# A change to a kernel

A Trainium2 kernel in raw Bass. Each change is traced through the code before it is run; then its result is given, and at the end why.

## The inputs

The reference program's inputs, by name, type and shape:

~~~text
x: float32 [6250, 128]
src: int32 [200000]
dst: int32 [200000]
edge_type_32: int32 [200000]
edge_weight: float32 [200000]
edge_weight1: float32 [200000, 1]
L0_gnn_W1: float32 [128, 256]
L0_gnn_b1: float32 [128]
L0_gnn_W2: float32 [128, 256]
L0_gnn_b2: float32 [128]
L1_gnn_weight: float32 [8, 128, 128]
L1_gnn_w_comp: float32 [32, 8]
L1_gnn_bias_param: float32 [128]
~~~

## The kernel

This version passes the check below. Parts that the changes do not touch are left out, as marked.

~~~python
import numpy as np
import concourse.bass as bass
from concourse import mybir
from contextlib import ExitStack
P = 128
N, E, D = 6250, 200000, 128
RELS, BASES = 32, 8
NBLK = -(-N // P)
NPAD = NBLK * P
NFULL = N // P
NREST = N - NFULL * P
HI = NPAD // P
TBLK = 13
TILES = 1568
# ... lines 15 to 23 left out
BATCH = 16
RING1 = 32
BY_ACT = 8
BY_POOL = 5
ON_DVE = BATCH - BY_POOL
ROW_GROUPS = [range(0, 5), range(5, 11), range(11, 18), range(18, 25)]
BY_SIGN = ROW_GROUPS[2][0]
SPAN = 8
STEP_TILES = 10
UNIT_TILES = 5
PARTS_OF_STEP = [(0, UNIT_TILES), (UNIT_TILES, STEP_TILES)]
HELD_UNITS = 7
HELD = HELD_UNITS * UNIT_TILES
BASIS = BASES * SPAN
REGION = 398
CLASSES = 7
CLASS_BLOCKS = NBLK // CLASSES
CLASS_TILES = 60
PER = 4
ROUNDS_SORTED = CLASS_TILES // PER
GROUPS = CLASSES * ROUNDS_SORTED
SLOTS = CLASSES * CLASS_TILES * P
PAD_RUN = SLOTS // P // 2
WIDE = 42
WIDE_BASIS = BASES * WIDE
STEPS = (TILES - REGION) // STEP_TILES
# ... lines 50 to 59 left out
CHUNKS = []
for first, sizes, bank0 in PASSES:
# ... lines 62 to 71 left out
OUT_CHUNKS = [(at, min(OUT_BLOCKS, NBLK - at)) for at in range(0, NBLK, OUT_BLOCKS)]
BLOCK_TILES = E // N
LATEST = 20
EARLIEST = LATEST + 2 * STEP_TILES - 2
NODES_SORTED = REGION * P * N // E
# ... lines 77 to 83 stand in the diff
    return max(AHEAD_S * r - EARLY_S, 0) // P
def group_of(i):
    return i % CLASSES * ROUNDS_SORTED + i // CLASSES
def ended_in(b):
    if b == NBLK - 1:
        return STEPS - 1
    return -(-(BLOCK_TILES * (b + 1) + LATEST - REGION) // STEP_TILES) - 1
EVENTS = [(ended_in(b), "gathered", b) for b in range(FIRST_G, NBLK)]
# ... lines 92 to 98 left out
def consumed(n):
    step, ring, b = EVENTS[n]
    return "kept" if in_both(b) and ring == "gathered" else "joined" if in_both(b) else "rectified"
def reused(n):
    step, ring, b = EVENTS[n]
    return b + RING_BLOCKS <= (NBLK - 1 if ring == "gathered" else LAST_S)
def wraps(n):
    step, ring, b = EVENTS[n]
# ... lines 107 to 109 left out
def events_to(step, what):
    return len([n for n, event in enumerate(EVENTS) if event[0] <= step and what(n)])
CHUNK_DONE = [max(EVENTS[n][0] for n in range(len(EVENTS)) if EVENTS[n][2] // OUT_BLOCKS == c) + 1 for c in range(len(OUT_CHUNKS))]
OUT_ORDER = sorted(range(len(OUT_CHUNKS)), key=lambda c: (CHUNK_DONE[c], c))
OUT_AT = []
for c in OUT_ORDER:
    OUT_AT.append(max(CHUNK_DONE[c], OUT_AT[-1] + 3 if OUT_AT and CHUNK_DONE[c] < STEPS - 2 else CHUNK_DONE[c]))
BLOCK_ORDER = [n for n in range(len(EVENTS)) if consumed(n) != "kept"]
def rectified_through(c):
    return len([n for n in BLOCK_ORDER if n <= max(m for m in BLOCK_ORDER if EVENTS[m][2] // OUT_BLOCKS == c)])
UNITS = []
for step in range(STEPS):
    if step == 0:
        UNITS.append((0, "turn", 0))
    UNITS.append((step, "tile", 0))
    if step < GROUPS:
        UNITS += [(step, "wide", i) for i in range(PER)]
# ... lines 127 to 132 stand in the diff
    return 2 * k + min(k, TYPED)
def scatter_after(t):
    return FIRST_SCATTER + t * 8 // 11
def rows_until(half):
    return sum(PARTS_OF_STEP[n % 2][1] - PARTS_OF_STEP[n % 2][0] for n in range(half % HELD_UNITS, half + 1, HELD_UNITS))
def groups_to(step):
    return min(step + 1, GROUPS)
def marked_to(step):
    return 2 * (step + 1) + groups_to(step)
# ... lines 142 to 156 left out
RING = 16
# ... lines 158 to 161 left out
def regular(nc, flag, x, src, dst, etype, w, w1, lin1, b1, lin2, b2, Wrel, wcomp, brel, out):
    with ExitStack() as ctx:
        def sb(name, shape, dt=F32):
            return ctx.enter_context(nc.sbuf_tensor(name, shape, dt))
        def sem(name):
            return nc.alloc_semaphore(name=name)
# ... lines 168 to 176 left out
        XT = sb("XT", [P, NPAD])
# ... lines 178 to 182 left out
        ident = sb("ident", [P, P])
        ident_h = sb("ident_h", [P, P], F16)
        ones = sb("ones", [P, P])
# ... lines 186 to 194 left out
        rel_of = sb("rel_of", [P, 2])
# ... lines 196 to 244 left out
        RELT = [cut(19328, 512), h1_flat[:, 5632:6144]]
        ETB = [cut(20864 + j * 512, 512).bitcast(I32) for j in range(2)]
        G = cut(0, HELD * D).rearrange("p (t c) -> p t c", c=D)
# ... lines 248 to 250 left out
        C2 = [cut(10880 + j * PER * WIDE_BASIS, PER * WIDE_BASIS).rearrange("p (t b j) -> p t b j", b=BASES, j=WIDE) for j in range(2)]
        HALF_ST2 = CLASS_BLOCKS * PER * P // 2
        ST2 = [h1_flat[:, j * HALF_ST2:(j + 1) * HALF_ST2].bitcast(BF16).rearrange("p (k e) -> p k e", e=PER * P) for j in range(2)]
        GT = [unused[:, j * 512:(j + 1) * 512] for j in range(2)]
        G2 = [cut(17280 + j * PER * D, PER * D).rearrange("p (t c) -> p t c", c=D) for j in range(2)]
        HR2 = [h1_flat[:, 3584 + j * 512:4096 + j * 512] for j in range(2)]
        HY2 = [h1_flat[:, 4608 + j * 512:5120 + j * 512] for j in range(2)]
        HR_SORTED, HR_MIXED = cut(20352, 512), cut(19840, 512)
        PLACE = XT[:, 5368:5368 + STEP_TILES * SPAN].rearrange("p (t j) -> p t j", j=SPAN)
        ETB2 = [XT[:, 5504 + j * 64:5568 + j * 64].bitcast(F16) for j in range(2)]
        RELT2 = [XT[:, 5632 + j * P:5760 + j * P] for j in range(2)]
# ... lines 262 to 287 left out
        def bank(b, n=512, off=0):
            return PS[:, b * 512 + off:b * 512 + off + n]
# ... lines 290 to 350 left out
        s_y = sem("residual_added")
# ... lines 352 to 360 left out
        s_low = sem("x1_low_parts_made")
        s_zero = sem("rings_zeroed")
# ... lines 363 to 368 stand in the diff
        s_c = sem("matrix_made")
        s_gath = [sem(f"nodes_gathered{j}") for j in range(HELD_UNITS)]
        s_u = sem("basis_sums_made")
        s_turned = sem("sources_turned_copied")
        s_bp = sem("blocks_multiplied")
        s_addg = sem("gathered_sums_added")
        s_adds = sem("sorted_sums_added")
        s_freed = sem("ring_blocks_zeroed")
        s_kept = sem("gathered_parts_kept")
        s_join = sem("parts_joined")
        s_act = sem("messages_rectified")
        s_resid = [sem(f"residual_loaded{j}") for j in range(2)]
        s_ft = sem("messages_transposed")
        s_out = [sem(f"out_stored{j}") for j in range(2)]
        s_sortc = sem("sort_constants_made")
        s_pad = sem("slots_padded")
        s_r4 = sem("region_records_made")
        s_memb = sem("members_marked")
# ... lines 387 to 421 left out
        def messages_of(c):
            if OUT_CHUNKS[c][0] > LAST_S:
                return HR2[c % 2]
            return HR_MIXED if sum(OUT_CHUNKS[c]) > LAST_S + 1 else HR_SORTED
        def ring_block(ring, b):
            at = b % RING_BLOCKS * P
            return (SUMS_G if ring == "gathered" else SUMS_S)[:, :, at:at + P]
# ... lines 429 to 435 stand in the diff
        def _(sp):
            NATDi, NATD2i = NATD.bitcast(I32), NATD2.bitcast(I32)
# ... lines 438 to 464 left out
            for k in range(4):
                sp.dma_start(wcd[k * RELS:(k + 1) * RELS, k, :], wcomp).then_inc(s_small, 16)
# ... lines 467 to 493 left out
            def types_spread(s):
# ... lines 495 to 499 left out
                if s >= 2:
                    sp.wait_ge(s_rel, marked_to(s - 2))
                if s < GROUPS:
                    first = group_of(s) * PER * P
                    for c in range(PER):
                        sp.dma_start(ETB2[s % 2][c * RELS:(c + 1) * RELS, :], bass.AP(srel_d.tensor, first + c * P, [[0, RELS], [1, P]])).then_inc(s_etb2[s % 2], 16)
                for t in range(4):
# ... lines 507 to 509 left out
                    sp.dma_start(to[:, 0:n, :], bass.AP(etype.tensor, tile * P, [[0, RELS], [4 * P, n], [1, P]])).then_inc(s_etb[s % 2], 16)
                    if t + 4 * n < STEP_TILES and tile + 4 * n == WHOLE:
                        sp.dma_start(to[:, n, 0:HALF_TILE], bass.AP(etype.tensor, WHOLE * P, [[0, RELS], [1, HALF_TILE]])).then_inc(s_etb[s % 2], 16)
# ... lines 513 to 516 left out
            def stored(m):
                at, nb = OUT_CHUNKS[OUT_ORDER[m]]
                sp.wait_ge(s_ln, len(CHUNKS) + m + 1)
                if at + nb <= NFULL:
                    sp.dma_start(rows(out, at, nb), HY2[m % 2][:, 0:nb * P].rearrange("p (b c) -> p b c", c=D)).then_inc(s_out[m % 2], 16)
                else:
                    sp.dma_start(out[NFULL * P:N, :], HY2[m % 2][0:NREST, 0:D]).then_inc(s_out[m % 2], 16)
# ... lines 524 to 531 left out
            def residual_loaded(m):
# ... lines 533 to 539 left out
                sp.dma_start(in_blocks(HY2[m % 2], nb), rows(x1_d, at, nb)).then_inc(s_resid[m % 2], 16)
            kept = loaded = 0
# ... lines 542 to 559 left out
        def _(pool):
# ... lines 561 to 567 left out
            nc.gpsimd.memset(ident[:], 1.0).then_inc(s_ident, 1)
# ... lines 569 to 631 left out
            kept = 0
# ... lines 633 to 652 left out
            for t in range(REGION, TILES):
                step, j = divmod(t - REGION, STEP_TILES)
                n, i = 2 * step + j // UNIT_TILES, j % UNIT_TILES
                if i == 0 and n >= HELD_UNITS:
                    half = n - HELD_UNITS
# ... lines 658 to 661 left out
        def _(act):
            act.wait_ge(s_heads, TBLK)
            for b in range(4):
                n = min(512, TBLK * P - b * 512)
                nc.scalar.activation(HEADS[:, b * 512:b * 512 + n], bank(b, n), ACT.Copy).then_inc(s_headc, 1)
            act.wait_ge(s_natw, 48)
            nc.scalar.activation(REC_of[:, 2, :], NATW.rearrange("p k c -> p (k c)"), ACT.Copy).then_inc(s_recw, 1)
# ... lines 669 to 677 left out
            for area in (NATS, NATE[:, 0:TYPED, :]):
                nc.scalar.activation(area, area.bitcast(I32), ACT.Copy).then_inc(s_natf, 1)
            act.wait_ge(s_wt, 1)
            nc.scalar.activation(WT_sb[:].rearrange("p a b -> p (a b)"), bank(7), ACT.Copy).then_inc(s_wtc, 1)
            def copied(k):
                n = windows_in(k)
                act.wait_ge(s_kt, k + 1)
                for j, t in enumerate((K1T, K2T, WWT)):
                    nc.scalar.activation(t[:, k * P:k * P + n], bank(6 + k % 2, n, j * P), ACT.Copy).then_inc(s_ktc, 1)
            def tiles(k):
                n = min(P, TILES - k * P)
                act.wait_ge(s_nt, k + 1)
                for j, t in ((0, SRC), (2, ET), (3, NORM)):
# ... lines 691 to 693 left out
                    nc.scalar.activation(t[:, k * P:k * P + m], bank(5, m, j * P), ACT.Copy).then_inc(s_ntc, 1)
            def weighted(n, q):
                if q == 0:
                    act.wait_ge(s_hot, n + 1)
                for i in (range(0, 4), range(4, BY_ACT))[q]:
                    v, r = n * BATCH + i, n % 2 * BATCH + i
                    nc.scalar.activation(S1[:, r, :], S1[:, r, :], ACT.Copy, scale=WWT[:, v:v + 1]).then_inc(s_wa, 1)
# ... lines 701 to 703 left out
            for k in range(WBLK):
                if k + 1 < WBLK:
                    copied(k + 1)
                for i in range(windows_in(k) // GROUP):
# ... lines 708 to 714 left out
                    nc.scalar.activation(ST[0:M1, n % 3, q * GROUP * P:(q + 1) * GROUP * P],
                                         PS[0:M1, q * GROUP * P:(q + 1) * GROUP * P], ACT.Copy).then_inc(s_ev, 1)
                    if i == 4 and k < TBLK:
                        tiles(k)
            def x_copied(c):
                n = min(4, NBLK - 4 * c) * P
                act.wait_ge(s_xt, c + 1)
                nc.scalar.activation(XT[:, c * 512:c * 512 + n], bank(7, n), ACT.Copy).then_inc(s_xtc, 1)
            for a, t in enumerate((SRC, LOC, ET, NORM)):
# ... lines 724 to 728 left out
                nc.scalar.activation(R4[:, :, a], t[:, 0:REGION], ACT.Copy).then_inc(s_r4, 1)
# ... lines 730 to 732 left out
            for h in PARTS:
                n = min(P, REGION - h * P)
                nc.scalar.activation(TOTALS[0:n, :, h], bank(7, CLASSES, 256 + h * CLASSES)[0:n, :], ACT.Copy).then_inc(s_totc, 1)
            for c, (at, nb, b) in enumerate(CHUNKS):
                n = nb * P
                act.wait_ge(s_hT, c + 1)
                nc.scalar.activation(XT[:, cols(at, nb)], bank(7, n), ACT.Relu, bias=bcol[:, 0:1]).then_inc(s_h1T, 1)
# ... lines 740 to 742 left out
                nc.scalar.activation(H1[:, at:at + nb, :].rearrange("p a b -> p (a b)"), bank(b, n), ACT.Copy).then_inc(s_h1, 1)
            def sorted_copied():
                act.wait_ge(s_tab2, 1)
                n = GROUPS * PER
                for t, at in ((LOC2, bank(7, n)), (NORM2, bank(0, n))):
                    nc.scalar.activation(t, at.rearrange("p (c q) -> p q c", c=PER), ACT.Copy).then_inc(s_sortcp, 1)
            def hidden(c):
# ... lines 750 to 753 left out
                nc.scalar.activation(HR[h][:, 0:n], bank(turned_bank(c), n), ACT.Relu, bias=bcol[:, 2:3]).then_inc(s_relu, 1)
            def squares(c):
# ... lines 756 to 758 left out
                for j in range(nb):
                    nc.scalar.activation(SQ[:, j * P:(j + 1) * P], bank(b, P, j * P), ACT.Square, accum_out=st[:, h, 0, j:j + 1]).then_inc(s_sq, 1)
                act.wait_ge(s_sq, at + nb)
                nc.scalar.activation(st[:, h, 1, 0:nb], st[:, h, 0, 0:nb], ACT.Sqrt).then_inc(s_nrm, 1)
            def deviation(c):
                nb, h = CHUNKS[c][1], c % 2
                act.wait_ge(s_var, c + 1)
                nc.scalar.activation(st[:, h, 3, 0:nb], mv[:, h, 0:nb, 1], ACT.Sqrt, bias=eps_ln[:, 0:1]).then_inc(s_std, 1)
            def applied(c):
# ... lines 768 to 770 left out
                for j in range(nb):
                    made = made_in(c)[:, j * P:(j + 1) * P]
                    last = nc.scalar.activation(made, made, ACT.Identity, scale=st[:, h, 4, j:j + 1], bias=st[:, h, 5, j:j + 1])
                last.then_inc(s_ln, 1)
            def halved(c):
                at, nb, b = CHUNKS[c]
                act.wait_ge(s_ln, c + 1)
                nc.scalar.activation(XS[:, at:at + nb, 0, :], in_blocks(made_in(c), nb), ACT.Copy).then_inc(s_high, 1)
                act.wait_ge(s_left, c + 1)
                nc.scalar.activation(XS[:, at:at + nb, 1, :], in_blocks(left_in(c), nb), ACT.Copy).then_inc(s_mid, 1)
            for p in range(4):
# ... lines 782 to 796 left out
                    if c < KEPT_CHUNK:
                        halved(c)
# ... lines 799 to 804 stand in the diff
                    act.wait_ge(s_c, 2 * (s - 1))
                    act.wait_ge(s_c2, groups_to(s - 2))
                n = (STEP_TILES + (PER if s < GROUPS else 0)) * BASES
                nc.scalar.activation(COEF[s % 2][:, 0:n], bank(7, n), ACT.Copy).then_inc(s_coefc, 1)
            def sources_copied(i):
                act.wait_ge(s_gs, i + 1)
                if i >= 2:
                    act.wait_ge(s_u, UNIT[i - 2, "turn", 0] + 1)
                nc.scalar.activation(GT[i % 2], bank(2), ACT.Copy).then_inc(s_gc, 1)
            def turned_copied(i):
                n = UNIT[i, "turn", 0]
# ... lines 816 to 822 stand in the diff
                if consumed(n) == "kept":
                    nc.scalar.activation(kept_part(b), product_at(), ACT.Copy).then_inc(s_kept, 1)
                else:
                    c = b // OUT_BLOCKS
                    earlier = [o for o in range(len(OUT_CHUNKS)) if o < c and messages_of(o) is messages_of(c)]
                    if earlier:
                        act.wait_ge(s_ft, OUT_ORDER.index(earlier[-1]) + 1)
                    to = messages_of(c)[:, b % OUT_BLOCKS * P:(b % OUT_BLOCKS + 1) * P]
                    if consumed(n) == "joined":
                        act.wait_ge(s_join, b - FIRST_G + 1)
                        nc.scalar.activation(to, kept_part(b), ACT.Relu, bias=bcol[:, 1:2]).then_inc(s_act, 1)
                    else:
                        nc.scalar.activation(to, product_at(), ACT.Relu, bias=bcol[:, 1:2]).then_inc(s_act, 1)
                if reused(n):
                    width = P + (SPAN if ring == "gathered" else WIDE) * wraps(n)
                    at = b % RING_BLOCKS * P
                    sums = (SUMS_G if ring == "gathered" else SUMS_S)[:, :, at:at + width]
                    nc.scalar.activation(sums, zero[:, 0:1].unsqueeze(2).to_broadcast([P, BASES, width]), ACT.Copy).then_inc(s_freed, 1)
            def rooted(m):
                at, nb = OUT_CHUNKS[OUT_ORDER[m]]
                h = m % 2
# ... lines 844 to 853 stand in the diff
                    halved(KEPT_CHUNK + s)
                for n in events_in(s - 1):
                    block_taken(n)
                for m in range(len(OUT_ORDER)):
                    if OUT_AT[m] == s - 1:
                        rooted(m)
                if s + 2 < GROUPS:
                    sources_copied(s + 2)
                if s + 2 < STEPS:
# ... lines 863 to 868 stand in the diff
            pe.wait_ge(s_ident, 2)
            for k in range(TBLK):
                pe.wait_ge(s_diag, k + 1)
                nc.tensor.matmul(bank(k // 4, P, k % 4 * P), ones[:], DIAG[:, k, :], start=True, stop=True).then_inc(s_heads, 1)
            pe.wait_ge(s_iota, 1)
            nc.tensor.matmul(bank(4, P), ident[:], iota[:], start=True, stop=True).then_inc(s_num, 1)
            pe.wait_ge(s_small, N_SMALL)
            for j in range(4):
                last = nc.tensor.transpose(bank(7, P, j * P), wtmp[:, j, :], ident[:])
# ... lines 878 to 932 left out
            def weight_sums(c):
# ... lines 934 to 941 left out
                nc.tensor.matmul(bank(7, nb * P), ones[:], ACC[p % 2][:, off:off + nb * P], start=True, stop=True).then_inc(s_rs, 1)
# ... lines 943 to 986 left out
            def sorted_transposed():
                pe.wait_ge(s_locn, 1)
                pe.wait_ge(s_sorted, 16)
                pe.wait_ge(s_y, PASS_CHUNKS[3][0])
# ... lines 991 to 995 left out
                nc.tensor.matmul(bank(7, 1, 500), ones[:], bad[:, 12:13], start=True, stop=True).then_inc(s_sortt, 1)
            for l in range(2):
                for p, (at, sizes, bank0) in enumerate(PASSES):
                    before = (l, p - 1) if p else (l - 1, 3)
                    for k in range(NBLK):
                        n = (l * 4 + p) * NBLK + k
                        pe.wait_ge(s_ld[n % 4], 16 * (n // 4 + 1))
                        if k == 0 and l * 4 + p >= 2:
# ... lines 1004 to 1006 left out
                            else:
                                pe.wait_ge(s_y, done - len(CHUNKS))
# ... lines 1009 to 1026 left out
                        if before[0] >= 0:
# ... lines 1028 to 1030 left out
                            if k % 4 == 0 and 1 <= k // 4 <= len(todo):
                                linear(before[0], todo[k // 4 - 1])
                            if k % 4 == 3 and 1 <= k // 4 <= len(todo):
                                turned(before[0], todo[k // 4 - 1])
# ... lines 1035 to 1038 left out
                    linear(1, c + 1)
                turned(1, c)
            def coefficients(s):
# ... lines 1042 to 1047 stand in the diff
                for q in range(-(-STEP_TILES // 4)):
                    k = min(4, STEP_TILES - 4 * q)
                    last = nc.tensor.matmul(bank(7, k * BASES, q * 4 * BASES), RELT[s % 2][0:k * RELS, q * P:(q + 1) * P],
                                            wcd[0:k * RELS, 0:k, :].rearrange("p a b -> p (a b)"), start=True, stop=True)
                last.then_inc(s_coef, 1)
            def sources(i, part):
# ... lines 1054 to 1057 left out
                first = group_of(i) // ROUNDS_SORTED * CLASS_BLOCKS
                begin, end = SOURCE_PARTS[part]
                pe.wait_ge(s_low, CHUNK_OF[first + end - 1] + 1)
                for j in range(begin, end):
                    for a, rows_part in enumerate((XS[:, first + j, 0, :], XS[:, first + j, 1, :], LOW[:, first + j, :])):
                        last = nc.tensor.matmul(bank(2), rows_part, ST2[i % 2][:, j, :],
                                                start=(j == 0 and a == 0), stop=(j == CLASS_BLOCKS - 1 and a == 2))
# ... lines 1065 to 1078 stand in the diff
                half = 2 * s + i
                pe.wait_ge(s_c, half + 1)
# ... lines 1081 to 1087 stand in the diff
                n = UNIT[i, "turn", 0]
# ... lines 1089 to 1113 stand in the diff
            def result_transposed(m):
# ... lines 1115 to 1123 stand in the diff
            coefficients(0)
            coefficients(1)
            for i in range(2):
                for part in range(len(SOURCE_PARTS)):
# ... lines 1128 to 1131 left out
            for s in range(OUT_AT[-1] + 1):
                if s < STEPS:
# ... lines 1134 to 1158 left out
        def _(dve):
            n_chain = [0]
            def link(ins):
                n_chain[0] += 1
                ins.then_inc(s_dve, 1)
                dve.wait_ge(s_dve, n_chain[0])
            nc.vector.memset(ones[:], 1.0).then_inc(s_const, 1)
# ... lines 1166 to 1171 left out
            for k in range(TBLK):
                nc.vector.tensor_scalar(DIAG[:, k, :], ident[:], hc[:, k:k + 1], None, ALU.mult).then_inc(s_diag, 1)
# ... lines 1174 to 1242 left out
            def batch(n):
                if n >= 2:
                    dve.wait_ge(s_bmm, (n - 1) * BATCH // GROUP)
                first = n % 2 * BATCH
                part, whole, rest = slice(first, first + ON_DVE), slice(first, first + BATCH), slice(first + BY_ACT, first + ON_DVE)
                nc.vector.tensor_tensor(S1[:, part, :], bank(4, M1).unsqueeze(1).to_broadcast([P, ON_DVE, M1]),
                                        each(K1T, n)[:, 0:ON_DVE, :].to_broadcast([P, ON_DVE, M1]), ALU.is_equal).then_inc(s_hot, 1)
                nc.vector.tensor_tensor(S2[:, whole, :], bank(4, P).unsqueeze(1).to_broadcast([P, BATCH, P]),
                                        each(K2T, n).to_broadcast([P, BATCH, P]), ALU.is_equal).then_inc(s_s2, 1)
# ... lines 1252 to 1314 left out
                nc.vector.tensor_tensor(SLOT, POS, SPILT, ALU.add).then_inc(s_pos, 1)
            def wide_places():
# ... lines 1317 to 1322 stand in the diff
                link(nc.vector.scalar_tensor_tensor(begun[:, 0:1], base_of[:, CLASSES - 1:CLASSES], -float(ROUNDS_SORTED), NODE[:, 0:1], ALU.mult, ALU.add))
                link(nc.vector.tensor_scalar(begun[:, 0:1], begun[:, 0:1], float(AHEAD_S), -float(EARLY_S), ALU.mult, ALU.add))
# ... lines 1325 to 1327 left out
                link(nc.vector.tensor_scalar(begun[:, 3:4], begun[:, 2:3], float(RING_NODES - WIDE), None, ALU.add))
# ... lines 1329 to 1353 left out
            def stats(h, nb, count, to, by_act=False):
# ... lines 1355 to 1364 left out
                for j in range(nb):
                    made = to[:, j * P:(j + 1) * P]
                    link(nc.vector.tensor_scalar(made, made, mv[:, h, j, 0:1], st[:, h, 4, j:j + 1], ALU.subtract, ALU.mult))
                dve.sem_inc(s_ln, 1)
            def finished(c):
# ... lines 1370 to 1378 left out
                dve.sem_inc(s_y, 1)
# ... lines 1380 to 1420 left out
                return t.unsqueeze(2).to_broadcast([P, k, n])
            def numbers(k, n):
# ... lines 1423 to 1438 stand in the diff
                link(nc.vector.tensor_tensor(PLACE, numbers(STEP_TILES, SPAN), spread(of_step(LOC, s), STEP_TILES, SPAN), ALU.is_equal))
                nc.vector.tensor_tensor(PLACE, PLACE, spread(of_step(NORM, s), STEP_TILES, SPAN), ALU.mult).then_inc(s_place, 1)
                dve.wait_ge(s_place, s + 1)
                dve.wait_ge(s_coefc, s + 1)
                coef = COEF[s % 2][:, 0:STEP_TILES * BASES].rearrange("p (t b) -> p t b", b=BASES)
                if s >= 2:
                    dve.wait_ge(s_u, UNIT[s - 2, "tile", 1] + 1)
                for first, end in PARTS_OF_STEP:
                    ks, n = slice(first, end), end - first
                    nc.vector.tensor_tensor(C[s % 2][:, ks, :, :], coef[:, ks, :].unsqueeze(3).to_broadcast([P, n, BASES, SPAN]),
                                            PLACE[:, ks, :].unsqueeze(2).to_broadcast([P, n, BASES, SPAN]), ALU.mult).then_inc(s_c, 1)
            def wide_matrix(i):
# ... lines 1451 to 1455 left out
                if i >= 2:
                    dve.wait_ge(s_u, UNIT[i - 2, "wide", PER - 1] + 1)
                dve.wait_ge(s_coefc, i + 1)
                coef = COEF[i % 2][:, STEP_TILES * BASES:(STEP_TILES + PER) * BASES].rearrange("p (t b) -> p t b", b=BASES)
                nc.vector.tensor_tensor(C2[i % 2], coef.unsqueeze(3).to_broadcast([P, PER, BASES, WIDE]),
                                        PLACE2.unsqueeze(2).to_broadcast([P, PER, BASES, WIDE]), ALU.mult).then_inc(s_c2, 1)
# ... lines 1462 to 1472 left out
            def tile_heads(s, i):
                first, end = PARTS_OF_STEP[i]
                return heads_loaded(table[0:1, REGION + s * STEP_TILES + first:REGION + s * STEP_TILES + end])
            def tile_added(s, i, j, base):
                n = UNIT[s, "tile", i]
                if j == 0:
                    dve.wait_ge(s_u, n + 1)
                count = added_tiles(s, i) - PARTS_OF_STEP[i][1] + PARTS_OF_STEP[i][0] + j
# ... lines 1481 to 1487 stand in the diff
                count = added_wide(i, c) - 1
# ... lines 1489 to 1495 stand in the diff
                step, ring, b = EVENTS[n]
                before = [m for m in events_in(step) if m < n and EVENTS[m][1] == ring and wraps(m)]
                if ring == "gathered":
                    dve.wait_ge(s_addg, added_after(step - 1, ring) + STEP_TILES + len(before))
                    nc.vector.tensor_tensor(SUMS_G[:, :, 0:SPAN], SUMS_G[:, :, 0:SPAN], SUMS_G[:, :, RING_NODES:RING_G], ALU.add).then_inc(s_addg, 1)
                else:
                    dve.wait_ge(s_adds, added_after(step - 1, ring) + PER + len(before))
                    nc.vector.tensor_tensor(SUMS_S[:, :, 0:WIDE], SUMS_S[:, :, 0:WIDE], SUMS_S[:, :, RING_NODES:RING_S], ALU.add).then_inc(s_adds, 1)
            def joined(n):
                step, ring, b = EVENTS[n]
                dve.wait_ge(s_bp, n + 1)
                dve.wait_ge(s_kept, b - FIRST_G + 1)
                nc.vector.tensor_tensor(kept_part(b), kept_part(b), product_at(), ALU.add).then_inc(s_join, 1)
            def summed(m):
                at, nb = OUT_CHUNKS[OUT_ORDER[m]]
# ... lines 1511 to 1517 stand in the diff
                for j in range(nb):
                    link(nc.vector.bn_aggr(mv[:, h, j, :], bn[:, h, j, :]))
                dve.sem_inc(s_var, 1)
            def normalized(m):
                at, nb = OUT_CHUNKS[OUT_ORDER[m]]
# ... lines 1523 to 1525 left out
                for j in range(nb):
                    made = HY2[h][:, j * P:(j + 1) * P]
                    link(nc.vector.tensor_scalar(made, made, mv[:, h, j, 0:1], st[:, h, 4, j:j + 1], ALU.subtract, ALU.mult))
# ... lines 1529 to 1544 stand in the diff
                if s < STEPS:
                    for j, base in enumerate(first):
# ... lines 1547 to 1554 stand in the diff
                if s < GROUPS:
                    wide_added(s, 0, wide[0])
                    wide_added(s, 1, wide[1])
                if s + 1 < GROUPS:
                    wide_matrix(s + 1)
                for n in events_in(s - 1):
                    if consumed(n) == "joined":
                        joined(n)
                for m in range(len(OUT_ORDER)):
                    if OUT_AT[m] == s - 2:
                        normalized(m)
                if s < STEPS:
# ... lines 1567 to 1569 left out
                    if s < GROUPS:
                        wide_added(s, 2, wide[2])
                        wide_added(s, 3, wide[3])
                    for j, base in enumerate(rest):
                        tile_added(s, 1, j, base)
                for n in events_in(s):
                    if wraps(n):
                        wrapped(n)
# ... lines 1578 to 1586 stand in the diff
    return not (isinstance(count, int) and count == 0)
def rounds(eng, n, step):
# ... lines 1589 to 1605 left out
        self.wide = self.bins + 1
# ... lines 1607 to 1619 left out
def general(nc, flag, x, src, dst, etype, w, w1, lin1, b1, lin2, b2, Wrel, wcomp, brel, out):
    with ExitStack() as ctx:
        def sb(name, shape, dt=F32):
            return ctx.enter_context(nc.sbuf_tensor("general_" + name, shape, dt))
        def sem(name):
            return ctx.enter_context(nc.semaphore("general_" + name))
# ... lines 1626 to 1639 left out
        G = sb("G", [P, RING, D + 1])
        sel = sb("sel", [P, RING, P])
        ident = sb("ident", [P, P])
# ... lines 1643 to 1645 left out
        ones = sb("ones", [P, P], F16)
# ... lines 1647 to 1672 left out
        bias = sb("bias", [1, 2, D])
# ... lines 1674 to 1702 left out
        def bank(b, n=512, off=0):
            return PS[:, b * 512 + off:b * 512 + off + n]
# ... lines 1705 to 1796 left out
                sp.dma_start(S[0][:, 0:RING, :], by_tile[:, 0:RING, :]).then_inc(srt[0]["first"], 16)
# ... lines 1798 to 1875 left out
        def _(act):
            with irregular(act):
# ... lines 1878 to 1969 left out
                def relations(i):
                    act.wait_ge(d["relT"], i + 1)
                    nc.scalar.activation(relT.rearrange("p a b -> p (a b)"), bank(0), ACT.Copy).then_inc(d["relTc"], 1)
# ... lines 1973 to 2007 left out
        def _(pe):
            with irregular(pe):
# ... lines 2010 to 2125 left out
                def relations(i):
                    pe.wait_ge(d["rel"], i + 1)
                    for q in range(4):
                        last = nc.tensor.matmul(bank(0, P, q * P), rel[:, q * QUART:(q + 1) * QUART, :].rearrange("p a b -> p (a b)"), ident_h[:], start=True, stop=True)
                    last.then_inc(d["relT"], 1)
# ... lines 2131 to 2173 left out
        def _(dve):
            with irregular(dve):
                n_chain = [0]
                def link(ins):
                    n_chain[0] += 1
                    ins.then_inc(s_dve, 1)
                    dve.wait_ge(s_dve, n_chain[0])
# ... lines 2181 to 2216 left out
                def starts(s):
                    st, d, L = SORTS[s], srt[s], SORTS[s].lanes
                    tiles, incl, ones_r, first = (tot[:, j, 0:st.bins] for j in range(4))
# ... lines 2220 to 2396 left out
                                nc.vector.tensor_tensor(a, a, sums(t), ALU.add).then_inc(d["add"][q], 1)
# ... lines 2398 to 2448 left out
                def relations(i):
                    dve.wait_ge(d["rec"][0], i + (1 + R0[2]))
                    nc.vector.tensor_tensor(rel, numbers(RELS), spread(rringf[:, :, 3], RELS), ALU.is_equal).then_inc(d["rel"], 1)
# ... lines 2452 to 2478 left out
                        nc.vector.tensor_tensor(a, a, bank(6 + t // HALF, DWIN, t % HALF * DWIN), ALU.add).then_inc(d["add"][q], 1)
# ... lines 2480 to 2490 left out
                def joined(i):
# ... lines 2492 to 2529 left out
~~~

## The check

Each version is built for the chip and then run in the instruction-level simulator with its race detector on. The run must end, and the outputs must be finite and agree with the reference within bounds. A version can fail by a data race, a semaphore race, a deadlock, NaN or inf, wrong values, a read of memory that it has not written, or a refusal by the build. The simulator fills memory that was never written with NaN and refuses most reads of bytes that still belong to an earlier tile.

## Change 1, to the kernel above

~~~diff
--- before.py
+++ after.py
@@ -77,7 +77,8 @@
 FIRST_G = (NODES_SORTED - 64) // P
 LAST_S = (NODES_SORTED + 64) // P
 AHEAD_S, EARLY_S = 112, 116
-UNIT_BANKS = [0, 1, 5, 6]
+UNIT_BANKS = [0, 1, 3, 4, 5, 6]
+RING_BANKS = len(UNIT_BANKS)
 KEPT_CHUNK = 10
 SOURCE_PARTS = [(0, 3), (3, 5), (5, CLASS_BLOCKS)]
 def sorted_begun(r):
@@ -127,6 +128,8 @@
     UNITS.append((step, "tile", 1))
     if step + 1 < GROUPS:
         UNITS.append((step + 1, "turn", 0))
+    UNITS += [(step, "result", m) for m in range(len(OUT_AT)) if OUT_AT[m] == step]
+UNITS += [(step, "result", m) for step in range(STEPS, OUT_AT[-1] + 1) for m in range(len(OUT_AT)) if OUT_AT[m] == step]
 UNIT = {u: n for n, u in enumerate(UNITS)}
 TYPED = -(-REGION // P)
 def copies_to(k):
@@ -363,6 +366,7 @@
         s_rel = sem("relations_marked")
         s_etb = [sem(f"types_spread{j}") for j in range(2)]
         s_etb2 = [sem(f"sorted_types_spread{j}") for j in range(2)]
+        s_apart = sem("relations_apart")
         s_coef = sem("coefficients_multiplied")
         s_coefc = sem("coefficients_copied")
         s_place = sem("places_scaled")
@@ -429,7 +433,7 @@
         def kept_part(b):
             return KEPT[:, (b - FIRST_G) * P:(b - FIRST_G + 1) * P]
         def product_at():
-            return bank(4, P)
+            return bank(7, P, 256)
         def in_blocks(t, nb):
             return t[:, 0:nb * P].rearrange("p (k c) -> p k c", c=D)
         @block.sync
@@ -799,6 +803,21 @@
                 if p == 2:
                     sorted_copied()
             nch = len(CHUNKS)
+            def relations(s):
+                if s >= 2:
+                    act.wait_ge(s_coef, s - 1)
+                full, last = STEP_TILES // 4 * P, STEP_TILES % 4 * RELS
+                act.wait_ge(s_etb[s % 2], 64 * (s // 2 + 1) + (16 if s == STEPS - 1 else 0))
+                nc.scalar.activation(RELT[s % 2][:, 0:full], ETB[s % 2][:, 0:full], ACT.Square, bias=rel_of[:, 0:1]).then_inc(s_apart, 1)
+                nc.scalar.activation(RELT[s % 2][0:last, full:full + P], ETB[s % 2][0:last, full:full + P], ACT.Square, bias=rel_of[0:last, 0:1]).then_inc(s_apart, 1)
+                if s < GROUPS:
+                    act.wait_ge(s_etb2[s % 2], 16 * PER * (s // 2 + 1))
+                    nc.scalar.activation(RELT2[s % 2], ETB2[s % 2], ACT.Square, bias=rel_of[:, 0:1]).then_inc(s_apart, 1)
+                act.wait_ge(s_apart, marked_to(s))
+                nc.scalar.activation(RELT[s % 2][:, 0:full], RELT[s % 2][:, 0:full], ACT.Relu, scale=-1.0, bias=ones[:, 0:1]).then_inc(s_rel, 1)
+                nc.scalar.activation(RELT[s % 2][0:last, full:full + P], RELT[s % 2][0:last, full:full + P], ACT.Relu, scale=-1.0, bias=ones[0:last, 0:1]).then_inc(s_rel, 1)
+                if s < GROUPS:
+                    nc.scalar.activation(RELT2[s % 2], RELT2[s % 2], ACT.Relu, scale=-1.0, bias=ones[:, 0:1]).then_inc(s_rel, 1)
             def coefficients_copied(s):
                 act.wait_ge(s_coef, s + 1)
                 if s >= 2:
@@ -816,7 +835,7 @@
                 act.wait_ge(s_u, n + 1)
                 if i >= 2:
                     act.wait_ge(s_u, UNIT[i - 2, "wide", PER - 1] + 1)
-                nc.scalar.activation(G2[i % 2].rearrange("p t c -> p (t c)"), bank(UNIT_BANKS[n % 4]), ACT.Copy).then_inc(s_turned, 1)
+                nc.scalar.activation(G2[i % 2].rearrange("p t c -> p (t c)"), bank(UNIT_BANKS[n % RING_BANKS]), ACT.Copy).then_inc(s_turned, 1)
             def block_taken(n):
                 step, ring, b = EVENTS[n]
                 act.wait_ge(s_bp, n + 1)
@@ -844,10 +863,13 @@
                 act.wait_ge(s_var, nch + m + 1)
                 nc.scalar.activation(st[:, h, 3, 0:nb], mv[:, h, 0:nb, 1], ACT.Sqrt, bias=eps_ln[:, 0:1]).then_inc(s_std, 1)
             act.wait_ge(s_const, 4)
+            relations(0)
+            relations(1)
             coefficients_copied(0)
             coefficients_copied(1)
             sources_copied(0)
             turned_copied(0)
+            relations(2)
             sources_copied(1)
             for s in range(OUT_AT[-1] + 3):
                 if KEPT_CHUNK + s < len(CHUNKS):
@@ -863,6 +885,8 @@
                     coefficients_copied(s + 2)
                 if s + 1 < GROUPS:
                     turned_copied(s + 1)
+                if s + 3 < STEPS:
+                    relations(s + 3)
         @block.tensor
         def _(pe):
             pe.wait_ge(s_const, 4)
@@ -1042,6 +1066,9 @@
                 pe.wait_ge(s_rel, marked_to(s))
                 if s:
                     pe.wait_ge(s_coefc, s)
+                before = events_to(s - 3, lambda n: True)
+                if before:
+                    product_taken(before - 1)
                 if s < GROUPS:
                     nc.tensor.matmul(bank(7, PER * BASES, STEP_TILES * BASES), RELT2[s % 2],
                                      wcd[0:PER * RELS, 0:PER, :].rearrange("p a b -> p (a b)"), start=True, stop=True)
@@ -1065,14 +1092,16 @@
                 if end == CLASS_BLOCKS:
                     last.then_inc(s_gs, 1)
             def unit_bank_free(n):
-                if n >= 4:
-                    step, kind, i = UNITS[n - 4]
+                if n >= RING_BANKS:
+                    step, kind, i = UNITS[n - RING_BANKS]
                     if kind == "tile":
                         pe.wait_ge(s_addg, added_tiles(step, i))
                     elif kind == "wide":
                         pe.wait_ge(s_adds, added_wide(step, i))
+                    elif kind == "turn":
+                        pe.wait_ge(s_turned, step + 1)
                     else:
-                        pe.wait_ge(s_turned, step + 1)
+                        pe.wait_ge(s_y, len(CHUNKS) + i + 1)
             def tiles_summed(s, i):
                 n = UNIT[s, "tile", i]
                 unit_bank_free(n)
@@ -1081,7 +1110,7 @@
                 pe.wait_ge(s_gath[half % HELD_UNITS], 16 * rows_until(half))
                 first, end = PARTS_OF_STEP[i]
                 for j in range(end - first):
-                    last = nc.tensor.matmul(bank(UNIT_BANKS[n % 4], BASIS, j * BASIS), G[:, half % HELD_UNITS * UNIT_TILES + j, :],
+                    last = nc.tensor.matmul(bank(UNIT_BANKS[n % RING_BANKS], BASIS, j * BASIS), G[:, half % HELD_UNITS * UNIT_TILES + j, :],
                                             C[s % 2][:, first + j, :, :].rearrange("p b j -> p (b j)"), start=True, stop=True)
                 last.then_inc(s_u, 1)
             def sources_turned(i):
@@ -1089,25 +1118,28 @@
                 unit_bank_free(n)
                 pe.wait_ge(s_gc, i + 1)
                 for c in range(PER):
-                    last = nc.tensor.transpose(bank(UNIT_BANKS[n % 4], P, c * P), GT[i % 2][:, c * P:(c + 1) * P], ident[:])
+                    last = nc.tensor.transpose(bank(UNIT_BANKS[n % RING_BANKS], P, c * P), GT[i % 2][:, c * P:(c + 1) * P], ident[:])
                 last.then_inc(s_u, 1)
             def wide_summed(i, c):
                 n = UNIT[i, "wide", c]
                 unit_bank_free(n)
                 pe.wait_ge(s_turned, i + 1)
                 pe.wait_ge(s_c2, i + 1)
-                nc.tensor.matmul(bank(UNIT_BANKS[n % 4], WIDE_BASIS), G2[i % 2][:, c, :], C2[i % 2][:, c, :, :].rearrange("p b j -> p (b j)"),
+                nc.tensor.matmul(bank(UNIT_BANKS[n % RING_BANKS], WIDE_BASIS), G2[i % 2][:, c, :], C2[i % 2][:, c, :, :].rearrange("p b j -> p (b j)"),
                                  start=True, stop=True).then_inc(s_u, 1)
+            def product_taken(n):
+                if consumed(n) == "kept":
+                    pe.wait_ge(s_kept, len([m for m in range(n + 1) if consumed(m) == "kept"]))
+                elif consumed(n) == "joined":
+                    pe.wait_ge(s_join, len([m for m in range(n + 1) if consumed(m) == "joined"]))
+                else:
+                    pe.wait_ge(s_act, len([m for m in range(n + 1) if consumed(m) != "kept"]))
             def block_multiplied(n):
                 step, ring, b = EVENTS[n]
                 pe.wait_ge(s_addg if ring == "gathered" else s_adds, added_after(step, ring))
+                pe.wait_ge(s_coefc, min(step + 3, STEPS))
                 if n:
-                    if consumed(n - 1) == "kept":
-                        pe.wait_ge(s_kept, len([m for m in range(n) if consumed(m) == "kept"]))
-                    elif consumed(n - 1) == "joined":
-                        pe.wait_ge(s_join, len([m for m in range(n) if consumed(m) == "joined"]))
-                    else:
-                        pe.wait_ge(s_act, len([m for m in range(n) if consumed(m) != "kept"]))
+                    product_taken(n - 1)
                 for a in range(BASES):
                     last = nc.tensor.matmul(product_at(), Wr[:, a, :], ring_block(ring, b)[:, a, :], start=(a == 0), stop=(a == BASES - 1))
                 last.then_inc(s_bp, 1)
@@ -1115,9 +1147,10 @@
                 c = OUT_ORDER[m]
                 at, nb = OUT_CHUNKS[c]
                 pe.wait_ge(s_act, rectified_through(c))
-                pe.wait_ge(s_y, len(CHUNKS) + m)
+                n = UNIT[OUT_AT[m], "result", m]
+                unit_bank_free(n)
                 for j in range(nb):
-                    last = nc.tensor.transpose(bank(3, P, j * P), messages_of(c)[:, j * P:(j + 1) * P], ident[:])
+                    last = nc.tensor.transpose(bank(UNIT_BANKS[n % RING_BANKS], P, j * P), messages_of(c)[:, j * P:(j + 1) * P], ident[:])
                 last.then_inc(s_ft, 1)
             pe.wait_ge(s_relu, len(CHUNKS))
             pe.wait_ge(s_y, len(CHUNKS))
@@ -1317,6 +1350,7 @@
                 link(nc.vector.tensor_copy(rel_of[:, 0:1].bitcast(I32), NODE[:, 0:1]))
                 link(nc.vector.tensor_scalar(rel_of[:, 0:1].bitcast(I32), rel_of[:, 0:1].bitcast(I32), RELS - 1, None, ALU.bitwise_and))
                 link(nc.vector.tensor_copy(rel_of[:, 1:2], rel_of[:, 0:1].bitcast(I32)))
+                link(nc.vector.tensor_scalar(rel_of[:, 0:1], rel_of[:, 1:2], -1.0, None, ALU.mult))
                 link(nc.vector.tensor_scalar(base_of[:, 0:CLASSES - 1], iota[:, 1:CLASSES], float(ROUNDS_SORTED), None, ALU.mult))
                 link(nc.vector.tensor_scalar(base_of[:, CLASSES:2 * CLASSES - 1], base_of[:, 0:CLASSES - 1], NODE[:, 0:1], None, ALU.is_le, ALU.add,
                                              accum_out=base_of[:, CLASSES - 1:CLASSES]))
@@ -1423,16 +1457,6 @@
                 return iota[:, 0:n].unsqueeze(1).to_broadcast([P, k, n])
             def of_step(t, s):
                 return t[:, REGION + s * STEP_TILES:REGION + (s + 1) * STEP_TILES]
-            def relations(s):
-                if s >= 2:
-                    dve.wait_ge(s_coef, s - 1)
-                if s < GROUPS:
-                    dve.wait_ge(s_etb2[s % 2], 16 * PER * (s // 2 + 1))
-                    nc.vector.tensor_scalar(RELT2[s % 2], ETB2[s % 2], rel_of[:, 1:2], None, ALU.is_equal).then_inc(s_rel, 1)
-                dve.wait_ge(s_etb[s % 2], 64 * (s // 2 + 1) + (16 if s == STEPS - 1 else 0))
-                full, last = STEP_TILES // 4 * P, STEP_TILES % 4 * RELS
-                nc.vector.tensor_scalar(RELT[s % 2][:, 0:full], ETB[s % 2][:, 0:full], rel_of[:, 1:2], None, ALU.is_equal).then_inc(s_rel, 1)
-                nc.vector.tensor_scalar(RELT[s % 2][0:last, full:full + P], ETB[s % 2][0:last, full:full + P], rel_of[0:last, 1:2], None, ALU.is_equal).then_inc(s_rel, 1)
             def matrix(s):
                 if s:
                     dve.wait_ge(s_c, 2 * s)
@@ -1481,7 +1505,7 @@
                 if count:
                     dve.wait_ge(s_addg, count)
                 a = SUMS_G[:, :, bass.ds(base, SPAN)]
-                nc.vector.tensor_tensor(a, a, bank(UNIT_BANKS[n % 4], BASIS, j * BASIS).rearrange("p (b j) -> p b j", j=SPAN), ALU.add).then_inc(s_addg, 1)
+                nc.vector.tensor_tensor(a, a, bank(UNIT_BANKS[n % RING_BANKS], BASIS, j * BASIS).rearrange("p (b j) -> p b j", j=SPAN), ALU.add).then_inc(s_addg, 1)
             def wide_added(i, c, base):
                 n = UNIT[i, "wide", c]
                 dve.wait_ge(s_u, n + 1)
@@ -1489,7 +1513,7 @@
                 if count:
                     dve.wait_ge(s_adds, count)
                 a = SUMS_S[:, :, bass.ds(base, WIDE)]
-                nc.vector.tensor_tensor(a, a, bank(UNIT_BANKS[n % 4], WIDE_BASIS).rearrange("p (b j) -> p b j", j=WIDE), ALU.add).then_inc(s_adds, 1)
+                nc.vector.tensor_tensor(a, a, bank(UNIT_BANKS[n % RING_BANKS], WIDE_BASIS).rearrange("p (b j) -> p b j", j=WIDE), ALU.add).then_inc(s_adds, 1)
             def wide_heads(s):
                 return heads_loaded(TABLE2[:, PER * group_of(s):PER * (group_of(s) + 1)]) if s < GROUPS else []
             def wrapped(n):
@@ -1511,7 +1535,8 @@
                 n, h = nb * P, m % 2
                 dve.wait_ge(s_ft, m + 1)
                 dve.wait_ge(s_resid[h], 16 * (m // 2 + 1))
-                nc.vector.tensor_tensor(HY2[h][:, 0:n], bank(3, n), HY2[h][:, 0:n], ALU.add).then_inc(s_y, 1)
+                made = bank(UNIT_BANKS[UNIT[OUT_AT[m], "result", m] % RING_BANKS], n)
+                nc.vector.tensor_tensor(HY2[h][:, 0:n], made, HY2[h][:, 0:n], ALU.add).then_inc(s_y, 1)
                 dve.wait_ge(s_y, len(CHUNKS) + m + 1)
                 for j in range(nb):
                     link(nc.vector.bn_stats(bn[:, h, j, :], HY2[h][:, j * P:(j + 1) * P]))
@@ -1529,16 +1554,13 @@
                 dve.sem_inc(s_ln, 1)
             dve.wait_ge(s_ln, len(CHUNKS))
             dve.wait_ge(s_node, 2 * len(CHUNKS))
-            relations(0)
-            relations(1)
             sources(0)
             matrix(0)
             wide_matrix(0)
             sources(1)
-            relations(2)
             sources(2)
             dve.wait_ge(s_zero, 2)
-            first = tile_heads(0, 0)
+            first, wide, rest = tile_heads(0, 0), wide_heads(0), tile_heads(0, 1)
             for s in range(OUT_AT[-1] + 3):
                 if KEPT_CHUNK + s < len(CHUNKS):
                     split(KEPT_CHUNK + s)
@@ -1547,8 +1569,6 @@
                         tile_added(s, 0, j, base)
                 if s + 1 < STEPS:
                     matrix(s + 1)
-                if s < STEPS:
-                    wide, rest = wide_heads(s), tile_heads(s, 1)
                 for m in range(len(OUT_ORDER)):
                     if OUT_AT[m] == s - 1:
                         summed(m)
@@ -1578,9 +1598,7 @@
                 if s + 3 < GROUPS:
                     sources(s + 3)
                 if s + 1 < STEPS:
-                    first = tile_heads(s + 1, 0)
-                if s + 3 < STEPS:
-                    relations(s + 3)
+                    first, wide, rest = tile_heads(s + 1, 0), wide_heads(s + 1), tile_heads(s + 1, 1)
 def up(n, m):
     return -(-n // m) * m
 def due(count):
~~~

### Trace

1. Hunks, in order.
 - `UNIT_BANKS` goes from four banks to six, `[0, 1, 3, 4, 5, 6]`; `RING_BANKS` is 6.
 - `UNITS` gains `"result"` entries after each step's entries, and again after the last step. `UNIT` is built from it.
 - New semaphore `s_apart`.
 - `product_at()` moves from bank 4 to bank 7, columns 256..383.
 - New ACT `relations(s)`: Square then Relu into `RELT`, `RELT2`, with `s_apart` and `s_rel`.
 - `turned_copied` uses modulo 6.
 - ACT calls `relations(0..2)` and later `relations(s + 3)`.
 - PE `coefficients` waits for products to be taken.
 - `unit_bank_free` gets a result case on `s_y`.
 - Tile, turn and wide units use modulo 6.
 - `product_taken` is factored out; `block_multiplied` waits on `s_coefc`.
 - `result_transposed` takes a ring bank instead of bank 3; `summed` reads that bank.
 - `rel_of[:, 0:1]` becomes minus the relation number.
 - DVE `relations` is removed; `tile_added` and `wide_added` use modulo 6; head loads move earlier.

2. The relation arithmetic. Square computes `(etype - rel)^2`, since `rel_of[:, 0:1]` is `rel_of[:, 1:2] * -1.0`. Relu of `-1 * d + 1` is 1 at d = 0 and 0 for d of 1, 4, 9 and so on. This equals `is_equal`. The input is int32 or fp16, ScalarE computes in fp32, and the bias is a `[P, 1]` fp32 operand. The last group uses 64 partitions for bias and data alike. The values hold.

3. Ordering inside `relations`. For s = 0 there are three Squares, `s_apart` = 3 = `marked_to(0)`, then three Relus. For s = 104, `marked_to` is 210 + 105 = 315, from 105 steps of 3. For s = 116 it is 234 + 105 = 339. Each wait needs every increment so far, so the in-place Relu sees finished data. Reuse of `RELT[s % 2]` is held by `act.wait_ge(s_coef, s - 1)`, meaning `coefficients(s - 2)` is complete.

4. The removed DVE block carried the waits on `s_coef`, `s_etb2` and `s_etb`; all three reappear on ACT. The DVE waits on `s_ln` and `s_node` that stood before it have no printed counterpart on ACT before `relations(0)`. Does anything still use `RELT`'s bytes (`cut(19328, 512)`, `h1_flat[:, 5632:6144]`) then? The deciding lines are left out. That stays open and carries no weight here. The writer of `rel_of` is linked on DVE in `wide_places`, before the sort results that ACT waits for in `sorted_copied`, as far as printed lines tell.

5. Bank 7 sharing. Coefficients take 14 * 8 = 112 columns, products columns 256..383, so the bytes are disjoint. The bank is one, and a PE write beside an ACT or DVE read in the same bank and quadrant is a collision by the Trainium skill's PSUM page. For a product of step 20, PE waits for `s_coefc` 23, which is coefficients 0..22 copied. `coefficients(23)` waits for all events to step 20 through `product_taken`. Reads of one and writes of the other are therefore separated in both directions. A `start=True` from coefficients clears bits only after a product's eight matmuls are issued and completed in order, so no sum is cut.

6. Bank reuse in the ring. Unit n reuses the bank of unit n - 6. A result's case waits `s_y` for `len(CHUNKS) + i + 1`, which `summed(i)` raises by reading that bank. The reuse condition matches the new reader.

7. The count of `s_u`. Who increments it? `tiles_summed`: `last.then_inc(s_u, 1)`. `sources_turned`: the same. `wide_summed`: `.then_inc(s_u, 1)`. `result_transposed` ends in `last.then_inc(s_ft, 1)` and nothing else; its body is printed whole. So a result takes an index in `UNITS` but gives no `s_u`. Consumers wait by that index, among others `dve.wait_ge(s_u, n + 1)` in `tile_added` and `wide_added`, `act.wait_ge(s_u, n + 1)` in `turned_copied`, and `UNIT[s - 2, "tile", 1] + 1` in `matrix`.

8. Could results all lie behind the last tile unit, which would make this harmless? `OUT_BLOCKS` is in lines left out, but `HY2` is 512 columns, so 4 blocks of 128 at most. `ended_in(19)` is ceil((32 * 20 + 20 - 398) / 10) - 1 = 27 - 1 = 26, so an output chunk ending at block 19 has `CHUNK_DONE` 27. Block 23 gives ceil(390 / 10) - 1 = 38. Block 47 gives ceil(1158 / 10) - 1 = 115. `OUT_AT` follows these with a spacing of 3 at most, so many results fall before step 116.

9. First trips: until the first result, r = 0 and index plus one equals the count. Step 0: turn 0 is index 0, tile 0 is 1, wide 2..5, tile 1 is 6, turn 1 is 7. All match.
 After one result, r = 1: a consumer of unit n waits until unit n + 1 by PE order has also finished. With a ring of six this may still move.
 After two results, r = 2: `turned_copied(s + 1)` needs two further increments after its turn. The next counted units are tile (s + 1, 0) and wide (s + 1, 0). `wide_summed(s + 1, 0)` does `pe.wait_ge(s_turned, i + 1)` = s + 2, which only `turned_copied(s + 1)` gives. PE waits for ACT and ACT waits for PE.

10. Is that cycle met while groups still run? `GROUPS` is 105; chunks ending at blocks 19, 23 and 27 finish about steps 27, 39 and 52, well below 105. So it is met mid-run.

11. Independent total: tile units 234, wide 420, turns 105, together 759, the most `s_u` can reach. `UNIT[116, "tile", 1]` is index 758 plus the results before it, so its `tile_added` waits for 759 + r with r > 0. No schedule can satisfy it. The unseen PE lines 1134 to 1158 are unchanged, and every shown unit already gives its own increment once.

12. Remaining places. The moved head loads read `TABLE2` and `table`, written long before the loop; the registers for `wide` and `rest` are reloaded only after the last `tile_added(s, 1, ...)`. The extra DVE `rel_of` link is legal.

13. Weighing. The possible overlap in step 4 cannot be settled. The index shift in steps 7 to 11 is certain on every schedule: `s_u` never reaches the values waited for. The forecast is a hang, with PE at `s_turned` and ACT at `s_u`.

Verdict before the run: it deadlocks (chance of passing: 3 in 100).

### Result

The version deadlocked.

~~~text
DeadlockException: Deadlock detected!
simulate(): machine quiescent with 5 timeline(s) still parked — deadlock:
  Core 0: PE waits for ACT, ACT waits for PE.
  The program has branches, so an instruction said to be still to come may never run.
  Core 0: PE is stuck at I-25654 (EventSemaphore, just before kernel.py:1128): sources_turned_copied (Sem202) is 41 and must be >= 42. ACT I-13871 (Activation, kernel.py:838) would add 1, but comes 1 instruction after I-13870, where ACT is stuck; 63 more instructions would add to it.
  Core 0: ACT is stuck at I-13870 (EventSemaphore, just before kernel.py:838): basis_sums_made (Sem201) is 289 and must be >= 290. PE I-25655 (Matmult, kernel.py:1128) would add 1, but comes 1 instruction after I-25654, where PE is stuck; 469 more instructions would add to it.
  Core 0: SP is stuck at I-2171 (DMACopy, kernel.py:525): normalized (Sem175) is 14 and must be >= 15. DVE I-40121 (EventSemaphore, just before kernel.py:1516) would add 1, but comes 31 instructions after I-40045, where DVE is stuck; 11 more instructions would add to it.
  Core 0: DVE is stuck at I-40045 (EventSemaphore, just before kernel.py:1508): basis_sums_made (Sem201) is 289 and must be >= 291. PE I-25655 (Matmult, kernel.py:1128) would add 1, but comes 1 instruction after I-25654, where PE is stuck; 469 more instructions would add to it.
  ... the rest is left out
~~~

## Trying a fix

Steps 7 and 9: two earlier results gave no `s_u` increment. PE at 289 needs `s_turned` 42; ACT needs 290, DVE 291. A non-final transpose of each result must raise `s_u`; the one-block chunk comes last, so no printed wait needs its increment. Left-out `UNIT` waits keep their counts.

~~~diff
--- before.py
+++ after.py
@@ -1152,4 +1152,6 @@
                 for j in range(nb):
                     last = nc.tensor.transpose(bank(UNIT_BANKS[n % RING_BANKS], P, j * P), messages_of(c)[:, j * P:(j + 1) * P], ident[:])
+                    if j == 0 and nb > 1:
+                        last.then_inc(s_u, 1)
                 last.then_inc(s_ft, 1)
             pe.wait_ge(s_relu, len(CHUNKS))
~~~

Each result of several blocks now adds one to `s_u` before the next unit, so index plus one equals the count again; `s_ft` still marks the last transpose and `summed` still waits for it. The remaining risk is the left-out PE loop: a result issued elsewhere than after the turn would disagree with `UNITS`. The overlap left open in step 4, and collisions in later steps, could also show. A pass is more likely than not. Chance of passing: 76 in 100.

The patched version passed the check.

The run confirms that counting results in `s_u` clears the deadlock; on a chip it was not run. The patch cures the fault and gives up nothing of the change. "must raise" is too strong: thresholds that leave the results out of the count would agree with `s_u` as well. Whether left-out lines hold further `UNIT` waits is not printed, and neither is the PE loop that issues the results; that they come at their places in `UNITS` rests on the run that passed. `s_u` now counts a result at its first transpose, so a reader of the result has to keep waiting for `s_ft`, as `summed` does.

## Why change 1 failed

A wait for a position in a list plus one asks for as many increments as there are entries up to that position. An entry before it that gives none leaves the wait one short, and it then depends on increments of later entries, which may wait for it in turn. The rule comes from the code: `s_u` waits use `UNITS` positions plus one. Before the change every entry was a tile, turn or wide unit, each of which raised `s_u`, while results stood outside the list on bank 3. On a chip, engines that wait for each other's semaphores in this way would hang too (not run).

The trace in hindsight. The forecast was right, for the real cause. Step 7 decided it; step 9 gave the exact PE and ACT cycle, and step 11's total of 759 agrees with the message: 289 + 1 + 469.

Step 8 is false in "with a spacing of 3 at most": `OUT_AT[-1] + 3` inside `max` makes consecutive results at least 3 steps apart before `STEPS - 2`. The finding stands without it, since the chunks ending at blocks 19 and 23 are done at steps 27 and 39, which gives the two results before turn 41.

Step 4's doubt rested on left-out lines. The patched version keeps the same ACT `relations`, so the check finds no race there; for the chip that is not run. Step 12's claim about `table` and `TABLE2` also leaned on unseen writers.

To carry over. When a new kind of entry is added to a list whose positions serve as semaphore thresholds, check at each wait that the increments given up to that entry match its threshold: either each new entry raises that semaphore once, or the thresholds leave it out of the count. An entry with no wait on that semaphore at or after it may go without, as the one-block result does here. Compare also the total of increments with the last threshold.
